# A change to a kernel

A Trainium2 kernel in Tile. Each change is traced through the code before it is run; then its result is given, and at the end why.

## The inputs

From the reference program:

~~~python
kernel_name = 'mk_cond_resid_d1_seqx_r2_c37050'
_drawn_inputs = setup_inputs
def setup_inputs(seed: int=0):
    np.random.seed(seed)
    _w = jnp.asarray
    def _rec_inputs():
        import jax
        import jax.numpy as jnp
        _rk = jax.random.key(seed)
        x = 7.22e-05 + 1 * jax.random.normal(jax.random.fold_in(_rk, 1), (8, 512, 1024), jnp.float32)
        _lenS = 512 - jax.random.randint(jax.random.fold_in(_rk, 7), (8,), 0, max(1, 512 // 4) + 1, jnp.int32)
        _lenS2 = 512 - jax.random.randint(jax.random.fold_in(_rk, 8), (8,), 0, max(1, 512 // 4) + 1, jnp.int32)
        cond_2048 = jax.random.bernoulli(jax.random.fold_in(_rk, 11), 0.5063, (8, 1024)).astype(jnp.float32)
        return (x, cond_2048)
    x, cond_2048 = _rec_inputs()
    def _L0_cond_setup():
        import jax, jax.numpy as jnp
        import numpy as np
        NH = 8
        NEG = -1e+30
        key = jax.random.key(seed)
        k1, k2, k3, k4 = jax.random.split(key, 4)
        B, D, T = (4, 512, 1024)
        x = jax.random.normal(k1, (B, D, T), dtype=jnp.float32)
        mask = jax.random.randint(k2, (B, T), 0, 2).astype(jnp.float32)
        lim = float(np.sqrt(6.0 / (D + D)))
        Wq = jax.random.uniform(k3, (D, D), dtype=jnp.float32, minval=-lim, maxval=lim)
        Wo = jax.random.uniform(k4, (D, D), dtype=jnp.float32, minval=-lim, maxval=lim)
        return {'x': x, 'mask': mask, 'Wq': Wq, 'Wo': Wo}
    _L0_cond_all = _L0_cond_setup()
    _L0_cond_in = {k: v for k, v in _L0_cond_all.items() if k in ('Wq', 'Wo')}
    del _L0_cond_all
    return {'x': x, 'cond_2048': cond_2048, 'L0_cond_Wq': _L0_cond_in['Wq'], 'L0_cond_Wo': _L0_cond_in['Wo']}
def setup_inputs(seed=0):
    import zlib
    import numpy as np
    out = dict(_drawn_inputs(seed))
    spreads = {}
    factors = {}
    for name, (base, spread) in spreads.items():
        noise = np.random.default_rng([zlib.crc32(name.encode()), seed]).standard_normal(out[name].shape)
        drawn = base * np.exp(spread * noise) if base else spread * noise
        out[name] = jnp.asarray(drawn.astype(out[name].dtype))
    for name, factor in factors.items():
        out[name] = (out[name] * factor).astype(out[name].dtype)
    return out
~~~

## The kernel

This version passes the check below.

~~~python
import math
from collections import deque
from contextlib import ExitStack
import concourse.bass as bass
import concourse.tile as tile
from concourse import mybir
from concourse.masks import make_identity
from concourse._compat import with_exitstack
F32 = mybir.dt.float32
AF = mybir.ActivationFunctionType
ALU = mybir.AluOpType
PSUM = bass.MemoryType.PSUM
DRAM = bass.MemoryType.DRAM
NH = 8
NEG = -1e30
BIG = 3.0e38
@with_exitstack
def kernel_body(
    ctx: ExitStack,
    tc: tile.TileContext,
    x: bass.AP,
    mask: bass.AP,
    wq: bass.AP,
    wo: bass.AP,
    out: bass.AP,
):
    nc = tc.nc
    B, D, T = x.shape
    P = 128
    DK = D // NH
    SCALE = 1.0 / math.sqrt(DK)
    ND = D // P
    NT = T // P
    NB = 512
    NN = T // NB
    G = NB // P
    const = ctx.enter_context(tc.tile_pool(name="const", bufs=1))
    sb = ctx.enter_context(tc.tile_pool(name="sb", bufs=2))
    ps = ctx.enter_context(tc.tile_pool(name="ps", bufs=2, space=PSUM))
    dr = ctx.enter_context(tc.tile_pool(name="dr", bufs=2, space=DRAM))
    ident = const.tile([P, P], F32, name="ident")
    make_identity(nc, ident)
    wqT = const.tile([P, ND, D], F32, name="wqT")
    woT = const.tile([P, ND, D], F32, name="woT")
    def bank(name):
        return ps.tile([P, NB], F32, tag="t", name=name, bufs=3)
    turns = [0]
    def evict(dst, src):
        turns[0] += 1
        if turns[0] % 2:
            nc.scalar.copy(dst, src)
        else:
            nc.vector.tensor_copy(dst, src)
    xs, cqs, ncs, npens = {}, {}, {}, {}
    def load_batch(b):
        xs[b] = []
        for c in range(ND):
            xt = sb.tile([P, T], F32, tag="x", name=f"x_{b}_{c}", bufs=2 * ND)
            nc.sync.dma_start(xt, x[b, c * P : (c + 1) * P, :])
            xs[b].append(xt)
        cq = sb.tile([P, NT], F32, tag="cq", name=f"cq_{b}")
        with nc.allow_non_contiguous_dma(reason="a column of the mask"):
            nc.sync.dma_start(cq, mask[b].rearrange("(t p) -> p t", p=P))
        n = sb.tile([P, T], F32, tag="nc", name=f"nc_{b}")
        nc.sync.dma_start(n, mask[b].partition_broadcast(P))
        npen = sb.tile([P, T], F32, tag="npen", name=f"npen_{b}")
        nc.gpsimd.tensor_scalar(npen, n, -1.0, NEG, ALU.add, ALU.mult)
        nc.gpsimd.tensor_scalar(n, n, -SCALE, None, ALU.mult)
        cqs[b], ncs[b], npens[b] = cq, n, npen
    def load_weights(w, wT, nm):
        wn = sb.tile([P, ND, D], F32, tag="eT", name=f"{nm}_n")
        nc.sync.dma_start(wn, w.rearrange("(c p) d -> p c d", p=P))
        for dc in range(ND):
            pt = bank(f"{nm}_t{dc}")
            for ec in range(ND):
                nc.tensor.transpose(
                    pt[:, ec * P : (ec + 1) * P], wn[:, ec, dc * P : (dc + 1) * P], ident
                )
            evict(wT[:, dc, :], pt)
    pairs = {}
    def prep_tasks(b, pr):
        qT = sb.tile([P, T], F32, tag="qT", name=f"qT_{b}_{pr}")
        kT = sb.tile([P, T], F32, tag="kT", name=f"kT_{b}_{pr}")
        v = sb.tile([P, NT, P], F32, tag="v", name=f"v_{b}_{pr}", bufs=3)
        pairs[b, pr] = (qT, kT, v)
        pq = {}
        def project(n, dcs):
            cols = slice(n * NB, (n + 1) * NB)
            if dcs[0] == 0:
                pq[n] = bank(f"pq_{b}_{pr}_{n}")
            for dc in dcs:
                nc.tensor.matmul(
                    pq[n],
                    wqT[:, dc, pr * P : (pr + 1) * P],
                    xs[b][dc][:, cols],
                    start=(dc == 0),
                    stop=(dc == ND - 1),
                )
            if dcs[-1] < ND - 1:
                return
            nc.vector.tensor_copy(qT[:, cols], pq.pop(n))
            nc.gpsimd.tensor_tensor(kT[:, cols], qT[:, cols], ncs[b][:, cols], ALU.mult)
        def values(g):
            pv = bank(f"pv_{b}_{pr}_{g}")
            for i in range(G):
                t = g * G + i
                nc.tensor.transpose(pv[:, i * P : (i + 1) * P], qT[:, t * P : (t + 1) * P], ident)
            evict(v[:, g * G : (g + 1) * G, :].rearrange("p a b -> p (a b)"), pv)
        tasks = [
            lambda n=n, h=h: project(n, list(range(h * ND // 2, (h + 1) * ND // 2)))
            for n in range(NN)
            for h in range(2)
        ]
        return tasks + [lambda g=g: values(g) for g in range(NT // G)]
    ss, ls, eTs, sums, avs, rbs, cTs = {}, {}, {}, {}, {}, {}, {}
    def scores(u):
        b, pr, qc = u
        qT, kT, _ = pairs[b, pr]
        nm = "%d_%d_%d" % u
        s = [ps.tile([P, T], F32, tag="s", name=f"s_{nm}_{j}") for j in range(2)]
        for n in range(NN):
            for j in range(2):
                h = slice(j * DK, (j + 1) * DK)
                nc.tensor.matmul(
                    s[j][:, n * NB : (n + 1) * NB],
                    qT[h, qc * P : (qc + 1) * P],
                    kT[h, n * NB : (n + 1) * NB],
                    start=True,
                    stop=True,
                )
        ss[u] = s
        ls[u] = [None, None]
        if qc % G == 0:
            sums[b, pr, qc // G] = sb.tile([P, 2, G], F32, tag="sum", name=f"sum_{nm}", bufs=3)
    def logits(u, j):
        b, pr, qc = u
        nm = "%d_%d_%d_%d" % (*u, j)
        l = sb.tile([P, T], F32, tag="l", name=f"l_{nm}", bufs=4)
        least = sb.tile([P, 1], F32, tag="least", name=f"least_{nm}", bufs=4)
        nc.vector.tensor_tensor_reduce(
            l, ss[u][j], npens[b], cqs[b][:, qc : qc + 1], BIG, ALU.add, ALU.min, least
        )
        ls[u][j] = (l, least)
    def exponents(u, j):
        b, pr, qc = u
        l, least = ls[u][j]
        acc = sums[b, pr, qc // G]
        nc.scalar.activation(
            l, l, AF.Exp, bias=least, scale=-1.0, accum_out=acc[:, j, qc % G : qc % G + 1]
        )
    def turn(u, j, g):
        b, pr, qc = u
        half = (b, pr, qc // G)
        if half not in eTs:
            eTs[half] = sb.tile([P, 2, NT, NB], F32, tag="eT", name="eT_%d_%d_%d" % half)
        e = ls[u][j][0]
        pt = bank("pt_%d_%d_%d_%d_%d" % (*u, j, g))
        for i in range(G):
            k = g * G + i
            nc.tensor.transpose(pt[:, i * P : (i + 1) * P], e[:, k * P : (k + 1) * P], ident)
        q = qc % G
        evict(
            eTs[half][:, j, g * G : (g + 1) * G, q * P : (q + 1) * P],
            pt.rearrange("p (a b) -> p a b", a=G),
        )
    def shares(half):
        b, pr, hf = half
        nm = "%d_%d_%d" % half
        acc = sums.pop(half)
        pt = bank(f"pr_{nm}")
        nc.tensor.transpose(pt[: 2 * G, :P], acc.rearrange("p a b -> p (a b)"), ident)
        ri = sb.tile([2 * G, P], F32, tag="ri", name=f"ri_{nm}")
        nc.vector.reciprocal(ri, pt[: 2 * G, :P])
        row = dr.tile([2, NB], F32, tag="row", name=f"row_{nm}")
        nc.sync.dma_start(row.rearrange("j (g p) -> (j g) p", p=P), ri)
        rb = sb.tile([P, NB], F32, tag="rb", name=f"rb_{nm}")
        for j in range(2):
            nc.sync.dma_start(rb[j * DK : (j + 1) * DK, :], row[j].partition_broadcast(DK))
        rbs[half] = rb
    def attend(half, k):
        b, pr, hf = half
        nm = "%d_%d_%d" % half
        v = pairs[b, pr][2]
        if k == 0:
            avs[half] = ps.tile([P, NB], F32, tag="av", name=f"av_{nm}", bufs=1)
        av = avs[half]
        for j in range(2):
            h = slice(j * DK, (j + 1) * DK)
            nc.tensor.matmul(
                av[h, :], v[:, k, h], eTs[half][:, j, k, :], start=(k == 0), stop=(k == NT - 1)
            )
        if k < NT - 1:
            return
        if hf == 0:
            cTs[b, pr] = sb.tile([P, T], F32, tag="cT", name=f"cT_{b}_{pr}", bufs=ND + 2)
        nc.vector.tensor_tensor(
            cTs[b, pr][:, hf * NB : (hf + 1) * NB], av, rbs.pop(half), ALU.mult
        )
        del avs[half], eTs[half]
        if hf == NN - 1 and pr == ND - 1:
            extra.extend(
                lambda ec=ec, n=n, h=h: output(b, ec, n, h)
                for ec in range(ND)
                for n in range(NN)
                for h in range(2)
            )
    pos = {}
    def output(b, ec, n, h):
        cols = slice(n * NB, (n + 1) * NB)
        if h == 0:
            pos[b, ec, n] = bank(f"po_{b}_{ec}_{n}")
        po = pos[b, ec, n]
        for dc in range(h * ND // 2, (h + 1) * ND // 2):
            nc.tensor.matmul(
                po,
                woT[:, dc, ec * P : (ec + 1) * P],
                cTs[b, dc][:, cols],
                start=(dc == 0),
                stop=(dc == ND - 1),
            )
        if h == 0:
            return
        o = sb.tile([P, NB], F32, tag="o", name=f"o_{b}_{ec}_{n}", bufs=3)
        nc.vector.tensor_tensor(o, po, xs[b][ec][:, cols], ALU.add)
        nc.gpsimd.dma_start(out[b, ec * P : (ec + 1) * P, cols], o)
    extra = deque()
    order = [(b, pr) for b in range(B) for pr in range(ND)]
    units = [(b, pr, qc) for b, pr in order for qc in range(NT)]
    with tc.manual_schedule():
        load_weights(wq, wqT, "wq")
        load_batch(0)
        for task in prep_tasks(*order[0]):
            task()
        load_weights(wo, woT, "wo")
        attending = deque()
        for i in range(len(units) + 2 * G):
            new = units[i] if i < len(units) else None
            old = units[i - 1] if 1 <= i <= len(units) else None
            if new:
                b, pr, qc = new
                if qc == 0:
                    if pr == 2 and b + 1 < B:
                        load_batch(b + 1)
                    nxt = order.index((b, pr)) + 1
                    if nxt < len(order):
                        extra.extend(prep_tasks(*order[nxt]))
                scores(new)
            for t in range(4):
                j, g = divmod(t, 2)
                if old:
                    turn(old, j, g)
                if new and g == 0:
                    logits(new, j)
                if new and g == 1:
                    exponents(new, j)
                if t % 2 == 0 and attending:
                    attend(*attending.popleft())
                if t % 2 == 1 and extra:
                    extra.popleft()()
            if old and old[2] % G == G - 1:
                half = (old[0], old[1], old[2] // G)
                shares(half)
                attending.extend((half, k) for k in range(NT))
            if old:
                del ls[old], ss[old]
        while extra:
            extra.popleft()()
_INS = ['x', 'cond_2048', 'L0_cond_Wq', 'L0_cond_Wo']
_OUTS = [((8, 512, 1024), 'float32')]
def kernel(**inputs):
    import numpy as _np
    import concourse.bacc as _bacc
    import concourse.tile as _tile
    from concourse import mybir as _mybir
    from concourse.bass_utils import run_bass_kernel_spmd as _run
    nc = _bacc.Bacc("TRN2", target_bir_lowering=False, num_devices=1)
    arrays, args = {}, []
    for name in _INS:
        a = _np.ascontiguousarray(inputs[name])
        arrays[f"in_{name}_dram"] = a
        args.append(nc.dram_tensor(f"in_{name}_dram", a.shape, _mybir.dt.from_np(a.dtype), kind="ExternalInput").ap())
    for i, (shape, dtype) in enumerate(_OUTS):
        dt = _mybir.dt.from_np(_np.dtype(dtype))
        args.append(nc.dram_tensor(f"out_{i}_dram", shape, dt, kind="ExternalOutput").ap())
    with _tile.TileContext(nc) as tc:
        kernel_body(tc, *args)
    r = _run(nc, [arrays], core_ids=[0])
    got = tuple(r.results[0][f"out_{i}_dram"] for i in range(len(_OUTS)))
    return got[0]
~~~

## The check

Each version is built for the chip and then run in the instruction-level simulator with its race detector on. The run must end, and the outputs must be finite and agree with the reference within bounds. A version can fail by a data race, a semaphore race, a deadlock, NaN or inf, wrong values, a read of memory that it has not written, or a refusal by the build. The simulator fills memory that was never written with NaN and refuses most reads of bytes that still belong to an earlier tile. Tile gives a tile its slot at its first write; tiles of one tag take their slots in the order in which the code first writes them, while other ready work may be reordered; a deadlock over slots is found when the kernel is built. The race detector takes semaphore waits and drains, with what follows from them, as order. Queue order serves between TensorE's matmuls and transposes, except in the row-tile case below; on another engine it does not order a compute instruction's write after an earlier compute instruction's read, whatever the distance. It also counts as data races, when nothing orders them, two engines on one PSUM bank and 32-partition quadrant, reads included; two matmuls from different row tiles of one tiling mode into one bank and quadrant; and two Pool instructions in which different Q7 cores both read or both write the same 16 partitions, the cores being counted from each operand's start partition. A wait on an engine's compute instruction covers its earlier compute instructions. Most reads of SBUF or PSUM bytes last written under another tensor's name are refused, padding included.

## Change 1, to the kernel above

~~~diff
--- before.py
+++ after.py
@@ -14,6 +14,7 @@
 NH = 8
 NEG = -1e30
 BIG = 3.0e38
+Q = 32
 @with_exitstack
 def kernel_body(
     ctx: ExitStack,
@@ -34,6 +35,7 @@
     NB = 512
     NN = T // NB
     G = NB // P
+    A = P // Q
     const = ctx.enter_context(tc.tile_pool(name="const", bufs=1))
     sb = ctx.enter_context(tc.tile_pool(name="sb", bufs=2))
     ps = ctx.enter_context(tc.tile_pool(name="ps", bufs=2, space=PSUM))
@@ -43,32 +45,31 @@
     wqT = const.tile([P, ND, D], F32, name="wqT")
     woT = const.tile([P, ND, D], F32, name="woT")
     def bank(name):
-        return ps.tile([P, NB], F32, tag="t", name=name, bufs=3)
-    turns = [0]
-    def evict(dst, src):
-        turns[0] += 1
-        if turns[0] % 2:
-            nc.scalar.copy(dst, src)
-        else:
-            nc.vector.tensor_copy(dst, src)
+        return ps.tile([P, NB], F32, tag="t", name=name, bufs=4)
     xs, cqs, ncs, npens = {}, {}, {}, {}
     def load_batch(b):
         xs[b] = []
         for c in range(ND):
-            xt = sb.tile([P, T], F32, tag="x", name=f"x_{b}_{c}", bufs=2 * ND)
+            xt = sb.tile([P, T], F32, tag="x", name=f"x_{b}_{c}", bufs=ND)
             nc.sync.dma_start(xt, x[b, c * P : (c + 1) * P, :])
             xs[b].append(xt)
+    def load_mask(b):
         cq = sb.tile([P, NT], F32, tag="cq", name=f"cq_{b}")
         with nc.allow_non_contiguous_dma(reason="a column of the mask"):
             nc.sync.dma_start(cq, mask[b].rearrange("(t p) -> p t", p=P))
-        n = sb.tile([P, T], F32, tag="nc", name=f"nc_{b}")
-        nc.sync.dma_start(n, mask[b].partition_broadcast(P))
+        n = sb.tile([P, NB], F32, tag="nc", name=f"nc_{b}")
+        for r in range(2):
+            nc.sync.dma_start(
+                n[r * DK : (r + 1) * DK, :],
+                mask[b, r * NB : (r + 1) * NB].partition_broadcast(DK),
+            )
+        nc.gpsimd.tensor_scalar(n, n, -SCALE, None, ALU.mult)
         npen = sb.tile([P, T], F32, tag="npen", name=f"npen_{b}")
-        nc.gpsimd.tensor_scalar(npen, n, -1.0, NEG, ALU.add, ALU.mult)
-        nc.gpsimd.tensor_scalar(n, n, -SCALE, None, ALU.mult)
+        nc.sync.dma_start(npen, mask[b].partition_broadcast(P))
+        nc.gpsimd.tensor_scalar(npen, npen, -1.0, NEG, ALU.add, ALU.mult)
         cqs[b], ncs[b], npens[b] = cq, n, npen
     def load_weights(w, wT, nm):
-        wn = sb.tile([P, ND, D], F32, tag="eT", name=f"{nm}_n")
+        wn = sb.tile([P, ND, D], F32, tag="r", name=f"{nm}_n")
         nc.sync.dma_start(wn, w.rearrange("(c p) d -> p c d", p=P))
         for dc in range(ND):
             pt = bank(f"{nm}_t{dc}")
@@ -76,195 +77,231 @@
                 nc.tensor.transpose(
                     pt[:, ec * P : (ec + 1) * P], wn[:, ec, dc * P : (dc + 1) * P], ident
                 )
-            evict(wT[:, dc, :], pt)
-    pairs = {}
+            if dc % 2:
+                nc.scalar.copy(wT[:, dc, :], pt)
+            else:
+                nc.vector.tensor_copy(wT[:, dc, :], pt)
+    q2s, k2s, v4s = {}, {}, {}
     def prep_tasks(b, pr):
-        qT = sb.tile([P, T], F32, tag="qT", name=f"qT_{b}_{pr}")
-        kT = sb.tile([P, T], F32, tag="kT", name=f"kT_{b}_{pr}")
-        v = sb.tile([P, NT, P], F32, tag="v", name=f"v_{b}_{pr}", bufs=3)
-        pairs[b, pr] = (qT, kT, v)
-        pq = {}
-        def project(n, dcs):
+        nm = f"{b}_{pr}"
+        qT = sb.tile([P, T], F32, tag="qT", name=f"qT_{nm}", bufs=1)
+        v = sb.tile([P, 2, NT, DK], F32, tag="v", name=f"v_{nm}", bufs=1)
+        def project(n):
             cols = slice(n * NB, (n + 1) * NB)
-            if dcs[0] == 0:
-                pq[n] = bank(f"pq_{b}_{pr}_{n}")
-            for dc in dcs:
+            pq = bank(f"pq_{nm}_{n}")
+            for dc in range(ND):
                 nc.tensor.matmul(
-                    pq[n],
+                    pq,
                     wqT[:, dc, pr * P : (pr + 1) * P],
                     xs[b][dc][:, cols],
                     start=(dc == 0),
                     stop=(dc == ND - 1),
                 )
-            if dcs[-1] < ND - 1:
+            nc.scalar.copy(qT[:, cols], pq)
+            if n < NN - 1:
                 return
-            nc.vector.tensor_copy(qT[:, cols], pq.pop(n))
-            nc.gpsimd.tensor_tensor(kT[:, cols], qT[:, cols], ncs[b][:, cols], ALU.mult)
+            for h in range(2):
+                rows = slice(h * DK, (h + 1) * DK)
+                q2 = sb.tile([P, T], F32, tag="q2", name=f"q2_{nm}_{h}", bufs=3)
+                nc.sync.dma_start(q2[0:DK, :], qT[rows, :])
+                nc.sync.dma_start(q2[DK:P, 0:NB], qT[rows, NB:T])
+                nc.sync.dma_start(q2[DK:P, NB:T], qT[rows, 0:NB])
+                k2 = sb.tile([P, NB], F32, tag="k2", name=f"k2_{nm}_{h}", bufs=3)
+                nc.gpsimd.tensor_tensor(k2, q2[:, 0:NB], ncs[b], ALU.mult)
+                q2s[b, pr, h], k2s[b, pr, h] = q2, k2
         def values(g):
-            pv = bank(f"pv_{b}_{pr}_{g}")
+            pv = bank(f"pv_{nm}_{g}")
             for i in range(G):
                 t = g * G + i
                 nc.tensor.transpose(pv[:, i * P : (i + 1) * P], qT[:, t * P : (t + 1) * P], ident)
-            evict(v[:, g * G : (g + 1) * G, :].rearrange("p a b -> p (a b)"), pv)
-        tasks = [
-            lambda n=n, h=h: project(n, list(range(h * ND // 2, (h + 1) * ND // 2)))
-            for n in range(NN)
-            for h in range(2)
-        ]
+            nc.scalar.copy(
+                v[:, :, g * G : (g + 1) * G, :].rearrange("p h t d -> p t h d"),
+                pv.rearrange("p (t h d) -> p t h d", t=G, h=2),
+            )
+            if g < NT // G - 1:
+                return
+            vd = dr.tile([2, P, NT * DK], F32, tag="vd", name=f"vd_{nm}")
+            for h in range(2):
+                nc.sync.dma_start(vd[h], v[:, h, :, :].rearrange("p t d -> p (t d)"))
+            for h in range(2):
+                v4 = sb.tile([P, A, NT * DK], F32, tag="v4", name=f"v4_{nm}_{h}", bufs=2)
+                v4s[b, pr, h] = v4
+                if h == 0:
+                    spread(b, pr, 0, vd)
+                else:
+                    later[b, pr] = lambda: spread(b, pr, 1, vd)
+        tasks = [lambda n=n: project(n) for n in range(NN)]
         return tasks + [lambda g=g: values(g) for g in range(NT // G)]
-    ss, ls, eTs, sums, avs, rbs, cTs = {}, {}, {}, {}, {}, {}, {}
+    later = {}
+    def spread(b, pr, h, vd):
+        for a in range(A):
+            nc.sync.dma_start(
+                v4s[b, pr, h][a * Q : (a + 1) * Q, :, :],
+                vd[h].rearrange("(g i) n -> i g n", i=Q),
+            )
+    es, rs, sums, tes, rbs, cTs, avs = {}, {}, {}, {}, {}, {}, {}
     def scores(u):
-        b, pr, qc = u
-        qT, kT, _ = pairs[b, pr]
-        nm = "%d_%d_%d" % u
-        s = [ps.tile([P, T], F32, tag="s", name=f"s_{nm}_{j}") for j in range(2)]
-        for n in range(NN):
-            for j in range(2):
-                h = slice(j * DK, (j + 1) * DK)
-                nc.tensor.matmul(
-                    s[j][:, n * NB : (n + 1) * NB],
-                    qT[h, qc * P : (qc + 1) * P],
-                    kT[h, n * NB : (n + 1) * NB],
-                    start=True,
-                    stop=True,
-                )
-        ss[u] = s
-        ls[u] = [None, None]
-        if qc % G == 0:
-            sums[b, pr, qc // G] = sb.tile([P, 2, G], F32, tag="sum", name=f"sum_{nm}", bufs=3)
-    def logits(u, j):
-        b, pr, qc = u
-        nm = "%d_%d_%d_%d" % (*u, j)
-        l = sb.tile([P, T], F32, tag="l", name=f"l_{nm}", bufs=4)
+        b, pr, h, c = u
+        nm = "%d_%d_%d_%d" % u
+        q2, k2 = q2s[b, pr, h], k2s[b, pr, h]
+        s = ps.tile([P, T], F32, tag="s", name=f"s_{nm}")
+        for r in range(2):
+            at = (c * P + r * NB) % T
+            nc.tensor.matmul(
+                s[:, r * NB : (r + 1) * NB],
+                q2[r * DK : (r + 1) * DK, at : at + P],
+                k2[r * DK : (r + 1) * DK, :],
+                start=True,
+                stop=True,
+            )
+        if c == 0:
+            sums[b, pr, h] = sb.tile([P, NT], F32, tag="sum", name=f"sum_{nm}")
+            rs[b, pr, h] = sb.tile([P, T // Q, NT, Q], F32, tag="r", name=f"r_{nm}")
+        e = sb.tile([P, T], F32, tag="e", name=f"e_{nm}", bufs=4)
         least = sb.tile([P, 1], F32, tag="least", name=f"least_{nm}", bufs=4)
         nc.vector.tensor_tensor_reduce(
-            l, ss[u][j], npens[b], cqs[b][:, qc : qc + 1], BIG, ALU.add, ALU.min, least
+            e, s, npens[b], cqs[b][:, c : c + 1], BIG, ALU.add, ALU.min, least
         )
-        ls[u][j] = (l, least)
-    def exponents(u, j):
-        b, pr, qc = u
-        l, least = ls[u][j]
-        acc = sums[b, pr, qc // G]
         nc.scalar.activation(
-            l, l, AF.Exp, bias=least, scale=-1.0, accum_out=acc[:, j, qc % G : qc % G + 1]
+            e, e, AF.Exp, bias=least, scale=-1.0, accum_out=sums[b, pr, h][:, c : c + 1]
         )
-    def turn(u, j, g):
-        b, pr, qc = u
-        half = (b, pr, qc // G)
-        if half not in eTs:
-            eTs[half] = sb.tile([P, 2, NT, NB], F32, tag="eT", name="eT_%d_%d_%d" % half)
-        e = ls[u][j][0]
-        pt = bank("pt_%d_%d_%d_%d_%d" % (*u, j, g))
-        for i in range(G):
-            k = g * G + i
-            nc.tensor.transpose(pt[:, i * P : (i + 1) * P], e[:, k * P : (k + 1) * P], ident)
-        q = qc % G
-        evict(
-            eTs[half][:, j, g * G : (g + 1) * G, q * P : (q + 1) * P],
-            pt.rearrange("p (a b) -> p a b", a=G),
+        es[u] = e
+    def turn(u):
+        b, pr, h, c = u
+        nc.vector.transpose(
+            rs[b, pr, h][:, :, c, :], es.pop(u).rearrange("p (b j) -> p b j", j=Q)
         )
-    def shares(half):
-        b, pr, hf = half
-        nm = "%d_%d_%d" % half
-        acc = sums.pop(half)
+    def shares(head):
+        b, pr, h = head
+        nm = "%d_%d_%d" % head
+        acc = sums.pop(head)
+        ri = sb.tile([P, NT], F32, tag="ri", name=f"ri_{nm}")
+        nc.vector.reciprocal(ri, acc)
         pt = bank(f"pr_{nm}")
-        nc.tensor.transpose(pt[: 2 * G, :P], acc.rearrange("p a b -> p (a b)"), ident)
-        ri = sb.tile([2 * G, P], F32, tag="ri", name=f"ri_{nm}")
-        nc.vector.reciprocal(ri, pt[: 2 * G, :P])
-        row = dr.tile([2, NB], F32, tag="row", name=f"row_{nm}")
-        nc.sync.dma_start(row.rearrange("j (g p) -> (j g) p", p=P), ri)
-        rb = sb.tile([P, NB], F32, tag="rb", name=f"rb_{nm}")
-        for j in range(2):
-            nc.sync.dma_start(rb[j * DK : (j + 1) * DK, :], row[j].partition_broadcast(DK))
-        rbs[half] = rb
-    def attend(half, k):
-        b, pr, hf = half
-        nm = "%d_%d_%d" % half
-        v = pairs[b, pr][2]
-        if k == 0:
-            avs[half] = ps.tile([P, NB], F32, tag="av", name=f"av_{nm}", bufs=1)
-        av = avs[half]
-        for j in range(2):
-            h = slice(j * DK, (j + 1) * DK)
-            nc.tensor.matmul(
-                av[h, :], v[:, k, h], eTs[half][:, j, k, :], start=(k == 0), stop=(k == NT - 1)
-            )
-        if k < NT - 1:
+        nc.tensor.transpose(pt[:NT, :P], ri, ident)
+        rt = sb.tile([NT, P], F32, tag="rt", name=f"rt_{nm}")
+        nc.scalar.copy(rt, pt[:NT, :P])
+        row = dr.tile([NT, P], F32, tag="row", name=f"row_{nm}")
+        nc.sync.dma_start(row, rt)
+        if h == 0:
+            rbs[b, pr] = sb.tile([P, T], F32, tag="rb", name=f"rb_{nm}", bufs=1)
+        nc.sync.dma_start(
+            rbs[b, pr][h * DK : (h + 1) * DK, :],
+            row.rearrange("t p -> (t p)").partition_broadcast(DK),
+        )
+    def attend(head, part):
+        b, pr, h = head
+        nm = "%d_%d_%d" % head
+        v4, r = v4s[head], rs[head]
+        if part == 0:
+            avs[head] = [bank(f"av_{nm}_{a}") for a in range(A)]
+        av = avs[head]
+        for g in range(part * A // 2, (part + 1) * A // 2):
+            for t in range(NT):
+                m = t % 2
+                for a in range(A):
+                    nc.tensor.matmul(
+                        av[a][m * DK : (m + 1) * DK, 0 : NT * Q],
+                        v4[a * Q : (a + 1) * Q, g, t * DK : (t + 1) * DK],
+                        r[a * Q : (a + 1) * Q, A * t + g, :, :].rearrange("p c j -> p (c j)"),
+                        start=(g == 0 and t < 2),
+                        stop=(g == A - 1 and t >= NT - 2),
+                    )
+        if part == 0:
             return
-        if hf == 0:
-            cTs[b, pr] = sb.tile([P, T], F32, tag="cT", name=f"cT_{b}_{pr}", bufs=ND + 2)
-        nc.vector.tensor_tensor(
-            cTs[b, pr][:, hf * NB : (hf + 1) * NB], av, rbs.pop(half), ALU.mult
-        )
-        del avs[half], eTs[half]
-        if hf == NN - 1 and pr == ND - 1:
-            extra.extend(
-                lambda ec=ec, n=n, h=h: output(b, ec, n, h)
-                for ec in range(ND)
-                for n in range(NN)
-                for h in range(2)
-            )
-    pos = {}
-    def output(b, ec, n, h):
+        rows = slice(h * DK, (h + 1) * DK)
+        if h == 0:
+            tes[b, pr] = [
+                sb.tile([P, NT, A, Q], F32, tag=f"te{m}", name=f"te{m}_{nm}", bufs=1)
+                for m in range(2)
+            ]
+            cTs[b, pr] = [
+                sb.tile([P, NB], F32, tag="cT", name=f"cT_{nm}_{n}", bufs=10) for n in range(NN)
+            ]
+        te = tes[b, pr]
+        for a in range(A):
+            for m in range(2):
+                nc.scalar.copy(
+                    te[m][rows, :, a, :],
+                    av[a][m * DK : (m + 1) * DK, 0 : NT * Q].rearrange("p (c j) -> p c j", j=Q),
+                )
+        del avs[head], rs[head]
+        flat = [te[m].rearrange("p c a j -> p (c a j)") for m in range(2)]
+        for n in range(NN):
+            cols = slice(n * NB, (n + 1) * NB)
+            nc.gpsimd.tensor_tensor(
+                flat[0][rows, cols], flat[0][rows, cols], flat[1][rows, cols], ALU.add
+            )
+            nc.gpsimd.tensor_tensor(
+                cTs[b, pr][n][rows, :], flat[0][rows, cols], rbs[b, pr][rows, cols], ALU.mult
+            )
+        if h == 1 and pr == ND - 1:
+            outs.extend(lambda ec=ec, n=n: output(b, ec, n) for n in range(NN) for ec in range(ND))
+    def output(b, ec, n):
+        nm = f"{b}_{ec}_{n}"
         cols = slice(n * NB, (n + 1) * NB)
-        if h == 0:
-            pos[b, ec, n] = bank(f"po_{b}_{ec}_{n}")
-        po = pos[b, ec, n]
-        for dc in range(h * ND // 2, (h + 1) * ND // 2):
+        xr = sb.tile([P, NB], F32, tag="xr", name=f"xr_{nm}")
+        nc.sync.dma_start(xr, x[b, ec * P : (ec + 1) * P, cols])
+        po = bank(f"po_{nm}")
+        for dc in range(ND):
             nc.tensor.matmul(
                 po,
                 woT[:, dc, ec * P : (ec + 1) * P],
-                cTs[b, dc][:, cols],
+                cTs[b, dc][n],
                 start=(dc == 0),
                 stop=(dc == ND - 1),
             )
-        if h == 0:
-            return
-        o = sb.tile([P, NB], F32, tag="o", name=f"o_{b}_{ec}_{n}", bufs=3)
-        nc.vector.tensor_tensor(o, po, xs[b][ec][:, cols], ALU.add)
+        o = sb.tile([P, NB], F32, tag="o", name=f"o_{nm}")
+        nc.scalar.copy(o, po)
+        nc.gpsimd.tensor_tensor(o, o, xr, ALU.add)
         nc.gpsimd.dma_start(out[b, ec * P : (ec + 1) * P, cols], o)
-    extra = deque()
     order = [(b, pr) for b in range(B) for pr in range(ND)]
-    units = [(b, pr, qc) for b, pr in order for qc in range(NT)]
+    heads = [(b, pr, h) for b, pr in order for h in range(2)]
+    preps, outs = deque(), deque()
     with tc.manual_schedule():
         load_weights(wq, wqT, "wq")
+        load_mask(0)
         load_batch(0)
         for task in prep_tasks(*order[0]):
             task()
         load_weights(wo, woT, "wo")
-        attending = deque()
-        for i in range(len(units) + 2 * G):
-            new = units[i] if i < len(units) else None
-            old = units[i - 1] if 1 <= i <= len(units) else None
-            if new:
-                b, pr, qc = new
-                if qc == 0:
-                    if pr == 2 and b + 1 < B:
+        last = None
+        for i in range(len(heads) + 1):
+            head = heads[i] if i < len(heads) else None
+            before = heads[i - 1] if i else None
+            if head:
+                b, pr, h = head
+                if h == 0:
+                    if pr == ND - 1 and b + 1 < B:
+                        load_mask(b + 1)
                         load_batch(b + 1)
                     nxt = order.index((b, pr)) + 1
                     if nxt < len(order):
-                        extra.extend(prep_tasks(*order[nxt]))
-                scores(new)
-            for t in range(4):
-                j, g = divmod(t, 2)
-                if old:
-                    turn(old, j, g)
-                if new and g == 0:
-                    logits(new, j)
-                if new and g == 1:
-                    exponents(new, j)
-                if t % 2 == 0 and attending:
-                    attend(*attending.popleft())
-                if t % 2 == 1 and extra:
-                    extra.popleft()()
-            if old and old[2] % G == G - 1:
-                half = (old[0], old[1], old[2] // G)
-                shares(half)
-                attending.extend((half, k) for k in range(NT))
-            if old:
-                del ls[old], ss[old]
-        while extra:
-            extra.popleft()()
+                        preps.extend(prep_tasks(*order[nxt]))
+                elif (b, pr) in later:
+                    pass
+            for s in range(NT // 2):
+                for c in (2 * s, 2 * s + 1):
+                    if head:
+                        scores((*head, c))
+                    if last:
+                        turn(last)
+                    last = (*head, c) if head else None
+                if s == 0 and before:
+                    shares(before)
+                if s in (1, 2) and before:
+                    attend(before, s - 1)
+                    if s == 2 and before[2] == 0:
+                        later.pop(before[:2])()
+                if s in (0, 3):
+                    if preps:
+                        preps.popleft()()
+                        if preps and head and head[2] == 1:
+                            preps.popleft()()
+                    elif outs:
+                        outs.popleft()()
+        while outs:
+            outs.popleft()()
 _INS = ['x', 'cond_2048', 'L0_cond_Wq', 'L0_cond_Wo']
 _OUTS = [((8, 512, 1024), 'float32')]
 def kernel(**inputs):
~~~

### Trace

**Step 1. The hunks in order.**
- Constants: `Q = 32` and `A = P // Q` = 4 are added.
- `bank`: tag `t` goes from 3 to 4 slots, and `evict` goes.
- `load_batch`: `x` drops to ND = 4 slots. `load_mask` is split off, with `nc` now [P, NB] and `npen` loaded by its own DMA.
- `load_weights`: `wn` moves to tag `r`.
- `prep_tasks`: makes `qT`, `q2`, `k2`, `v`, the DRAM tile `vd`, and `v4` (2 slots, second half deferred through `later`).
- `scores`/`turn`: K = 64 matmuls into `s` and a VectorE block transpose into `r`.
- `shares`: builds `rb` through DRAM.
- `attend`: four row tiles into four `t` banks, then `te0`/`te1` (1 slot each) and `cT`, now [P, NB] with `bufs=10`.
- `output`: reloads x into `xr`.
- Main loop: one head per trip, queues `preps` and `outs`.

**Step 2. Space.** PSUM: `t` has 4 banks, and `s` is 4 KiB x 2 slots = 4 banks, so 8 of 8.

SBUF in bytes per partition:
- const 512 + 8192 + 8192 = 16896
- x 16384, nc 4096, npen 8192, r 2 x 32768 = 65536
- qT 4096, v 4096, q2 12288, k2 6144, v4 16384
- e 16384, rb 4096, te 8192, cT 20480
- xr 4096, o 4096, rt 1024

These come to 212480. The narrow tiles cq, sum, ri and least add about 320 if each is rounded to 32 bytes, which gives 212800. 208 KiB is 212992. It fits by a hair under that rounding; the allocator's exact padding is not printed, so a small doubt stays.

**Step 3. Are the scores right?** For r = 1, `at = (c*P + NB) % T`, and the lower half of `q2` holds token (j + 512) mod 1024. For c = 0, at = 512 and the token is 0; for c = 7, at = 384 and the token is 896. Both equal c*128. `k2` takes columns 0:NB of `q2`, which are tokens 0-511 above and 512-1023 below, and `n` is loaded to match. The two row tiles (0 and 64) write columns 0-511 and 512-1023 of `s`, which are two different banks. No row-tile collision follows.

**Step 4. Does the block layout agree?** The Trainium skill's VectorE page says a VectorE transpose works in independent 32x32 blocks. So `r[a*32+j, b, c, i]` is e of query c*128 + a*32 + i and key b*32 + j. `v4[a*32+i, g, t*64+d]` comes from `vd` row g*32+i, which is key t*128 + g*32 + i. The matmul uses block `A * t + g`, the same key. Row tile a writes only `av[a]`, one bank each, so row tiles never share a bank. `start` is set at g = 0, t = 0 and t = 1, once for each pair of quadrants (m = 0, 1), whose bits are separate. The arithmetic closes.

**Step 5. The `v4` slots.** (p,0) is live until `attend` part 1 at head (p,1), s = 2. (p+1,0) is spread at head (p,1), s = 0, into the slot of (p-1,1), which was attended at head (p,0). Then `later.pop` spreads (p,1) after the last reader of (p,0) has been written. Two slots are enough.

**Step 6. The `t` banks across the two parts of `attend`.** Part 0 at s = 1 takes all four. Up to part 1 at s = 2 only `scores` and `turn` run, and they use no `t` bank. Part 1 evacuates all four to `te`. This closes only if the `te` slot becomes free.

**Step 7. Do ten `cT` slots suffice?** A batch takes 4 pairs x 2 = 8 tiles, and the next pair takes two more. The slots are freed by `output`, which reads `cTs[b, dc][n]` for every dc. Each n = 0 tile of batch 0 is therefore read by outputs ec = 0..3 with n = 0. The pace of `outs` has to be counted.

`preps` gets NN + NT // G = 2 + 2 = 4 tasks at each h = 0.
- Head (.,.,0): s = 0 pops project(0); s = 3 pops project(1).
- Head (.,.,1): s = 0 pops values(0) and, through the inner `if`, values(1); s = 3 finds `preps` empty and takes one `outs`.

So there is one output per pair while preps remain, against eight per batch.

**Step 8. Follow batch 0 into batch 1.** `outs` is filled in `attend((0,3,1), 1)` at head (1,0,0), s = 2.
- Head (1,0,1): s = 2 first writes `cT` of (1,0), slots 9 and 10. At s = 3 comes output ec 0, n 0.
- Head (1,1,1): s = 2 needs the 11th tile, `cT` of (1,1), n = 0. Every slot is held: the n = 0 tiles of batch 0 still have readers ec 1, 2, 3, and the n = 1 tiles have four readers each.
- The remaining n = 0 outputs come later in the code: ec 1 at head (1,1,1) s = 3, ec 2 at (1,2,1) s = 3, ec 3 at (1,3,1) s = 3.

The first write of the 11th tile, the GpSimd `ALU.mult` into `cTs[b, pr][n]`, must wait for the matmul of output (0,3,0).

**Step 9. Can reordering rescue it?** That output could run early only if it had a `t` bank. Tiles of tag `t` are first written in code order, and before `po_0_3_0` come the four `av` banks of head (1,2,0), taken at head (1,2,1). Those banks are released by `nc.scalar.copy(te[m][rows, ...])` into the `te` of pair (1,2). `te0` and `te1` have one slot each, so these copies wait until pair (1,1)'s `te` has been read. Its reader is the very `ALU.mult` that waits for a `cT` slot.

The circle is: `cT` (1,1) n = 0 waits for output ec 3, which needs a `t` bank behind `av` (1,2,0), which needs `te` of (1,2), which needs the mult of (1,1), which needs that `cT` slot. It holds without assuming a strict GpSimd queue. With code order kept it is shorter still: the `k2` of pair (1,3) sits behind the stuck mult on GpSimd, and the scores of (1,3) precede output ec 3 on TensorE.

**Step 10. Remaining places.** `x` with 4 slots: batch b+1 is loaded at head (b,3,0), after the projections of (b,3) were written during pair (b,2); this closes. `vd`: the deferred spread of p is written before head (p+1,1), where the `vd` of p+2 is first written; this closes. GpSimd now works on `rows` 64:128 beside full-height instructions. Counted from the start partition these use cores 0-3 where the others use 4-7, so an unordered pair may count as a race. Whether Tile orders them is not printed, and it would be met only when the program runs.

**Step 11. Weighing.** The slot circle of steps 8 and 9 is certain on every schedule, and is met while the kernel is built. The GpSimd core question would come later, and the tight SBUF sum is probably within the limit. The forecast is a deadlock over slots.

Verdict before the run: it deadlocks (chance of passing: 4 in 100).

### Result

The version deadlocked.

~~~text
DeadlockException: Deadlock detected!
Tile cT_1_1_0_0_2995 (needed by I-3006, InstTensorTensor from kernel.py::235) is waiting for a slot of tag 'cT' of pool 'sb' (bufs=10); all of that tag's slots are held by cT_0_0_0_0_497, cT_0_0_0_1_498, cT_0_1_0_0_991, cT_0_1_0_1_992, cT_0_2_0_0_1485, cT_0_2_0_1_1486, cT_0_3_0_0_1996, cT_0_3_0_1_1997, cT_1_0_0_0_2490, cT_1_0_0_1_2491.
Tile rb_1_2_0_3311 (needed by I-3312, InstDMACopy from kernel.py::188) is waiting for a slot of tag 'rb' of pool 'sb' (bufs=1); all of that tag's slots are held by rb_1_1_0_2806.
Tile te0_1_2_0_3498 (needed by I-3502, InstTensorCopy from kernel.py::224) is waiting for a slot of tag 'te0' of pool 'sb' (bufs=1); all of that tag's slots are held by te0_1_1_0_2993.
Tile po_0_2_0_3536 (needed by I-3537, InstMatmult from kernel.py::247) is waiting for a slot of tag 't' of pool 'ps' (bufs=4); all of that tag's slots are held by av_1_2_0_0_3350, av_1_2_0_1_3351, av_1_2_0_2_3352, av_1_2_0_3_3353.
If the tiles on a line above must be live at the same time, raise bufs= for their tag or give some of them another tag.
  line 322, in kernel: with _tile.TileContext(nc) as tc:
~~~

## Trying a fix

The message shows this: `cT_1_1_0_0` meets ten held `cT` slots, while `po_0_2_0` waits behind the four `av_1_2_0` banks, and those behind `te0_1_1_0`. Outputs must leave `outs` sooner. The Pool hazard of step 10 is mended too, by combining both heads at full height.

~~~diff
--- before.py
+++ after.py
@@ -227,12 +227,14 @@
                 )
         del avs[head], rs[head]
+        if h == 0:
+            return
         flat = [te[m].rearrange("p c a j -> p (c a j)") for m in range(2)]
         for n in range(NN):
             cols = slice(n * NB, (n + 1) * NB)
             nc.gpsimd.tensor_tensor(
-                flat[0][rows, cols], flat[0][rows, cols], flat[1][rows, cols], ALU.add
+                flat[0][:, cols], flat[0][:, cols], flat[1][:, cols], ALU.add
             )
             nc.gpsimd.tensor_tensor(
-                cTs[b, pr][n][rows, :], flat[0][rows, cols], rbs[b, pr][rows, cols], ALU.mult
+                cTs[b, pr][n], flat[0][:, cols], rbs[b, pr][:, cols], ALU.mult
             )
         if h == 1 and pr == ND - 1:
@@ -299,5 +301,5 @@
                         if preps and head and head[2] == 1:
                             preps.popleft()()
-                    elif outs:
+                    if outs:
                         outs.popleft()()
         while outs:
~~~

The four n = 0 outputs of batch 0 are written by head (1,1,0), s = 0, and all eight by (1,2,0), s = 0. The first writes of `cT` for (1,1) come later, at (1,2,0), s = 2. Pair (1,3) then finds n = 1 slots. All printed Pool operations start at partition 0. `te` and `rb` are read before the next pair writes them. No space is added, but the tight SBUF sum and unseen races remain. Chance of passing: 72 in 100.

The patched version passed the check.

The run confirms a cure for the check, which is no chip run: outputs now leave `outs` before the `cT` slots are needed. The runs shown do not tell whether the full-height Pool hunk is needed. That hunk gives up combining the first head early. A second `outs` pop at h = 1, s = 3 would be another place; no run tried it.

## Why change 1 failed

The rule stated with the check is that tiles of one tag are first written in code order; a slot frees only after the last use of its tile. Before the change, `extra` had 16 turns per pair, six for preps, leaving ten for a batch's 16 output tasks. With ND + 2 `cT` slots, they finished within two pairs, and banks of `attend` did not empty into a one-slot `te`.

On a chip. The build stops while the instructions are being ordered, so no program exists and nothing reaches a chip.

The trace in hindsight. The forecast was right. Step 7's count of one output per pair decided it, and steps 8 and 9 carried it to the reported slots. The message shows the first blocked output as `po_0_2_0`; step 9 followed `po_0_3_0`, which lies behind it and must also run.

One false step, for `te1`: step 9's "Its reader is the very `ALU.mult`". The mult reads `flat[0]`, so only `te0`; `te1` is read by the `ALU.add` instructions. The message lists only `te0`. Step 9 also left out `rb`.

Step 2's space doubt is settled: the patched version keeps these pools. Step 10's Pool-core question stays open in these runs: the first stopped in the build, and the patched version no longer has the `rows` operands on GpSimd.

To carry over. When tiles wait in a few slots for deferred consumers, count how many consumers the loop writes per trip and compare with the tiles made. Then check whether the consumer that frees a slot needs a slot of any tag, PSUM banks included, that is held behind the blocked producer.
